# A change to a kernel

A Trainium2 kernel in raw Bass. Each change is traced through the code before it is run; then its result is given, and at the end why.

## The inputs

The reference program's inputs, by name, type and shape:

~~~text
L0_attn_x: float32 [4, 1024, 128]
L0_attn_w_in: float32 [128, 128]
L0_attn_log_lambda: float32 [128]
L0_attn_w_out: float32 [128, 128]
L0_attn_D_skip: float32 [128]
L0_attn_ln1_g: float32 [128]
L0_attn_ln1_b: float32 [128]
L0_attn_ln2_g: float32 [128]
L0_attn_ln2_b: float32 [128]
L0_attn_w1: float32 [256, 128]
L0_attn_b1: float32 [256]
L0_attn_w2: float32 [128, 256]
L0_attn_b2: float32 [128]
L0_ffn_router_w: float32 [128, 64]
L0_ffn_shared_gate_w: float32 [128, 64]
L0_ffn_shared_up_w: float32 [128, 64]
L0_ffn_shared_down_w: float32 [64, 128]
L0_ffn_expert_gate_k: float32 [64, 128, 64]
L0_ffn_expert_up_k: float32 [64, 128, 64]
L0_ffn_expert_down_k: float32 [64, 64, 128]
L1_ffn_router_w: float32 [32, 128]
L1_ffn_router_bias: float32 [32]
L1_ffn_gate_w: float32 [32, 128, 128]
L1_ffn_up_w: float32 [32, 128, 128]
L1_ffn_down_w: float32 [32, 128, 128]
L1_ffn_sgate_w: float32 [512, 128]
L1_ffn_sup_w: float32 [512, 128]
L1_ffn_sdown_w: float32 [128, 512]
~~~

## The kernel

This version passes the check below. Parts that the changes do not touch are left out, as marked.

~~~python
import concourse.bass as bass
from concourse import mybir
from contextlib import ExitStack
P = 128
SEQS, T, D = 4, 1024, 128
CH = 512
NT = CH // P
HALVES = T // CH
CHUNKS = SEQS * HALVES
TILES = SEQS * T // P
E0, I0 = 64, 64
E1 = 32
M0 = E0 * I0 // P
M1 = E1
U0 = M0 + 1
U1 = M1 + 4
HEADS, HD = 16, 8
HG = HEADS // 4
# ... lines 19 to 24 stand in the diff
V_END = 9
S_IN, S_OUT, S_W1, S_W2, S_R0, S_R1 = 0, 128, 256, 512, 768, 832
S_END = 864
# ... lines 28 to 38 left out
def order1(half):
    entries, s, total = [], 0, len(STEPS[half]) + TAIL
    for t in range(U1):
        if t < HG:
            entries.append(("stack", t))
        entries.append(("unit", t))
        while s < total and s * (U1 - 3) < (t - 1) * total:
# ... lines 46 to 52 left out
ORDER0 = [("unit", t) for t in range(U0)]
class Beside:
    def __init__(self, parts=iter(())):
        self.parts = parts
        self.due = next(parts, None)
    def after(self, unit):
        while self.due is not None and self.due <= unit:
            self.due = next(self.parts, None)
def two_layers(nc, x, weights0, weights1, small, vectors, bias1, constants, x1, out):
    F, R, I = mybir.dt.float32, mybir.dt.float32r, mybir.dt.int32
    ALU, ACT, AX = mybir.AluOpType, mybir.ActivationFunctionType, mybir.AxisListType
    ctx = ExitStack()
    with ctx:
        def sb(name, shape, dt=F):
# ... lines 67 to 69 left out
        x_ln = sb("x_ln", [P, NT, D])
        x_res = sb("x_res", [P, NT, D])
        w_hi = sb("w_hi", [P, U1, 3, P], R)
        w_lo = sb("w_lo", [P, U1, 3, P], R)
        stage = sb("stage", [P, RING, 3 * P])
# ... lines 75 to 79 left out
        router_hi = sb("router_hi", [P, E0 + E1], R)
        router_lo = sb("router_lo", [P, E0 + E1], R)
        onehot1 = sb("onehot1", [2 * E1, E1], R)
        sel = sb("sel", [P, 4, P], R)
        sel0_keys = sb("sel0_keys", [P, E0 * I0], R)
        sel0 = sel0_keys
# ... lines 86 to 92 left out
        x2 = x2_flat.rearrange("p (t d) -> p t d", t=NT)
        prob = work[:, :].rearrange("p (a j t) -> p a j t", a=2, j=4)
        values = sb("values", [P, HALVES * NT, HEADS, VW])
        xn = sb("xn", [P, NT, D])
        rows = sb("rows", [P, NT, D])
# ... lines 98 to 103 left out
        cst = sb("cst", [P, C_SEL])
# ... lines 105 to 113 left out
        aff = sb("aff", [P, NT, E0])
        scores1 = sb("scores1", [P, NT, E1 + 4])
        picked = sb("picked", [P, NT, E0])
# ... lines 117 to 119 left out
        ident = cst[:, C_ID:C_ID + P]
        ps = ctx.enter_context(nc.psum_tensor("ps", [P, 8, 512], F))
# ... lines 122 to 124 left out
        whi_done = [sem("whi_done0"), sem("whi_done1")]
        wlo_done = [sem("wlo_done0"), sem("wlo_done1")]
        setup_act, setup_dve = sem("setup_act"), sem("setup_dve")
        v_step = sem("v_step")
        waited_dve, waited_pool, waited_sp = map(sem, ("waited_dve", "waited_pool", "waited_sp"))
        names = ("norm_done xn_done pe_xt xhi_done xlo_done pe_logits pe_mask mask_rows mask_done "
                 "y_done pe_gt x_new").split()
        L = [{n: sem(f"{n}{i}") for n in names} for i in range(2)]
        unit = "pe_g pe_u pe_m gate_act gate_done prod_done hid_done hhi_done hlo_done pe_down".split()
        N = [{n: sem(f"{n}{i}") for n in unit} for i in range(2)]
        u0_done, pe_ut, u_done, pe_up, v_done, y_scan = map(sem, "u0_done pe_ut u_done pe_up v_done y_scan".split())
        pe_z, z_done, pe_zt, h0_done, pe_ht, h_done = map(sem, "pe_z z_done pe_zt h0_done pe_ht h_done".split())
        pe_f, relu_done, pe_z2, z2_done, pe_z2t, s_done = map(sem, "pe_f relu_done pe_z2 z2_done pe_z2t s_done".split())
        aff_exp = sem("aff_exp")
        logit_done, score_exp, val_done, y_tanh = map(sem, "logit_done score_exp val_done y_tanh".split())
# ... lines 140 to 142 left out
        def nth(b, half, per_chunk, k):
            return b * (HALVES * per_chunk) + (half * per_chunk + k)
# ... lines 145 to 148 left out
        def causal_after(half, s):
            before = 2 * sum(diagonal(0, k) for _, k in STEPS[0]) * half
            return before + 2 * sum(diagonal(half, k) for _, k in STEPS[half][:s + 1])
# ... lines 152 to 154 left out
        UNITS, MASKED, ORDER = (U0, U1), (M0, M1), ((ORDER0, ORDER0), ORDER1)
        def slot(layer, half, t):
            return (half * UNITS[layer] + t) % 2
        STAGE_USES = [(U0 + RING - 1 - r) // RING for r in range(RING)]
        def staged(layer, t):
            r = (t + layer * U0) % RING
            return r, 16 * (t // RING + 1) if not layer else 16 * ((t + U0) // RING + 1)
        block = ctx.enter_context(nc.Block())
        @block.sync
        def _(sp):
            def tiles(dram, b, half):
# ... lines 166 to 173 stand in the diff
                        sp.wait_ge(wlo_done[0], U0 - RING + t + 1)
                    r, _ = staged(layer, t)
                    sp.dma_start(stage[:, r, :], src[t, :, :]).then_inc(s_stage[r], 16)
# ... lines 177 to 179 left out
            def load_res(src, b, half):
                sp.dma_start(x_res[:, :, :], tiles(src, b, half)).then_inc(s_xres, 16)
            def next_ln(layer, b, half, src, next_b, next_half):
                wait_alone(L[layer]["xn_done"], nth(b, half, 1, 1))
                load_ln(src, next_b, next_half)
            def store(layer, b, half, dst):
                wait_alone(L[layer]["x_new"], nth(b, half, 1, 1))
                sp.dma_start(tiles(dst, b, half), x_res[:, :, :]).then_inc(s_store[layer], 16)
# ... lines 188 to 194 stand in the diff
                    load_res(src, b, 1)
                    next_ln(layer, b + 1, 0, src, b + 1, 1)
                    store(layer, b, 1, dst)
                    load_res(src, b + 1, 0)
                last_loads()
                store(layer, SEQS - 1, 0, dst)
                load_res(src, SEQS - 1, 1)
                units()
                store(layer, SEQS - 1, 1, dst)
            sp.dma_start(cst[:, :], constants[:, 0:C_SEL]).then_inc(s_small, 16)
            load_ln(x, 0, 0)
            sp.dma_start(vec[:, :], vectors).then_inc(s_small, 16)
# ... lines 207 to 214 stand in the diff
            act.wait_ge(s_small, 80)
            nc.scalar.activation(lam[:, 0:1], vec[:, V_LL:V_LL + 1], ACT.Exp, scale=-1.0).then_inc(setup_act, 1)
            nc.scalar.activation(sel[:, :, :].rearrange("p a b -> p (a b)"), sel_raw[:, :], ACT.Copy).then_inc(setup_act, 1)
            nc.scalar.activation(onehot1[:, :], cst[0:2 * E1, C_OH1:C_OH1 + E1], ACT.Copy).then_inc(setup_act, 1)
            def split_hi(layer, t):
                r, count = staged(layer, t)
                act.wait_ge(s_stage[r], count)
                if layer and t < U0:
# ... lines 223 to 228 stand in the diff
                                                scale=rstd[:, 1, t:t + 1])
                last.then_inc(done, 1)
            def prelude0(b, half):
                c = L[0]
                def at(k, per=1):
                    return nth(b, half, per, k)
# ... lines 235 to 273 stand in the diff
                c = L[1]
                def at(k, per=1):
                    return nth(b, half, per, k)
                yield 6
                act.wait_ge(c["norm_done"], at(1))
                normalise(x_ln, xn, c["xn_done"])
                yield 8
                act.wait_ge(c["pe_xt"], at(1))
                nc.scalar.activation(x_hi[:, half, :], ps[:, A_BANK, :], ACT.Copy).then_inc(c["xhi_done"], 1)
                yield 15
                act.wait_ge(logit_done, at(1))
                nc.scalar.activation(aff[:, :, 0:E1], aff[:, :, 0:E1], ACT.Exp).then_inc(score_exp, 1)
# ... lines 286 to 292 stand in the diff
                    act.wait_ge(n["hid_done"], nth(b, half, units, t + 1))
                    if not first or t >= 2:
                        act.wait_ge(n["pe_down"], nth(b, half, units, t - 1))
# ... lines 296 to 302 left out
                for kind, t in ORDER[layer][half]:
                    if kind == "unit":
                        a = slot(layer, half, t)
                        act.wait_ge(n["pe_g"], nth(b, half, units, t + 1))
                        if not first or t >= 2:
                            act.wait_ge(n["hid_done"], nth(b, half, units, t - 1))
                        nc.scalar.activation(gate[:, a, :], ps[:, 2 * pair_of(layer, half, kind, t), :],
                                             ACT.Tanh if layer else ACT.Silu,
                                             scale=0.5 if layer else 1.0).then_inc(n["gate_act"], 1)
                        if not first or t >= 1:
                            hi(t - 1)
# ... lines 314 to 321 stand in the diff
                                             ACT.Copy).then_inc(q_done, 1)
                    elif t < len(STEPS[half]):
                        step, c0 = STEP0[half] + t, first_col(half, STEPS[half][t][1])
                        for p in range(2):
                            act.wait_ge(pe_s, b * (2 * ALL_STEPS) + 2 * step + p + 1)
                            if (not first or t >= 2) and p == 0:
                                act.wait_ge(pe_pv, b * ALL_STEPS + step - 1)
                            bank = 2 * pair_of(layer, half, kind, t, p)
                            nc.scalar.activation(prob[:, step % 2, 2 * p:2 * p + 2, c0:CH], ps[:, bank:bank + 2, c0:CH],
                                                 ACT.Exp, scale=HD ** -0.5).then_inc(exp_done, 1)
                if final:
# ... lines 333 to 349 stand in the diff
            chunk(1, SEQS - 1, 1, Beside(), final=True)
        @block.vector
        def _(dve):
# ... lines 353 to 360 left out
            def norm(src, done, first, second, third):
                yield first
                for t in range(NT):
                    last = nc.vector.bn_stats(stats[:, t, :], src[:, t, :])
                link_alone(last)
                for t in range(NT):
                    last = nc.vector.bn_aggr(mv[:, t, :], stats[:, t, :])
                link(last)
                link(nc.vector.tensor_scalar(var[:, :], mv[:, :, 1], LN_EPS, None, ALU.add))
                yield second
                link(nc.vector.tensor_scalar(rstd[:, 0, :].bitcast(I), var[:, :].bitcast(I), -0.5, 1597463007.0,
                                             ALU.mult, ALU.add))
                for i in range(3):
                    y, y2 = rstd[:, i % 2, :], rstd[:, (i + 1) % 2, :]
                    link(nc.vector.tensor_tensor(newton[:, :], y, y, ALU.mult))
                    if i == 1:
                        yield third
                    link(nc.vector.scalar_tensor_tensor(out=newton[:, :], in0=newton[:, :], scalar=-0.5, in1=var[:, :],
                                                        op0=ALU.mult, op1=ALU.mult))
                    link(nc.vector.scalar_tensor_tensor(out=y2, in0=newton[:, :], scalar=1.5, in1=y,
                                                        op0=ALU.add, op1=ALU.mult))
                nc.vector.scalar_tensor_tensor(out=shift[:, :], in0=mv[:, :, 0], scalar=-1.0, in1=rstd[:, 1, :],
                                               op0=ALU.mult, op1=ALU.mult).then_inc(done, 1)
            def spread(a, n):
                return a.unsqueeze(2).to_broadcast([P, NT, n])
            def bank_rows(bank):
                return ps[:, bank, :].rearrange("p (t d) -> p t d", t=NT)
            def mask_rows(neg, experts, c):
# ... lines 389 to 391 left out
                nc.vector.tensor_tensor(msk[:, :, experts:2 * experts], neg, msk[:, :, 0:experts],
                                        ALU.subtract).then_inc(c["mask_rows"], 1)
            def prelude0(b, half):
                c = L[0]
# ... lines 396 to 453 stand in the diff
                c = L[1]
                def at(k, per=1):
# ... lines 456 to 462 stand in the diff
                                        ALU.subtract).then_inc(c["xlo_done"], 1)
                yield 14
                dve.wait_ge(c["pe_logits"], at(1))
                lg = aff[:, :, 0:E1]
                link(nc.vector.tensor_tensor(lg, ps[:, A_BANK, 0:NT * E1].rearrange("p (t e) -> p t e", t=NT),
                                             bias_sb[:, :].unsqueeze(1).to_broadcast([P, NT, E1]), ALU.add))
                link(nc.vector.tensor_reduce(rsum[:, 0, :], lg, AX.X, ALU.max))
                nc.vector.tensor_tensor(lg, lg, spread(rsum[:, 0, :], E1), ALU.subtract).then_inc(logit_done, 1)
                yield 15
                dve.wait_ge(score_exp, at(1))
                link(nc.vector.tensor_reduce(rsum[:, 0, :], lg, AX.X, ALU.add))
                link(nc.vector.reciprocal(rsum[:, 1, :], rsum[:, 0, :]))
                link_alone(nc.vector.tensor_tensor(scores1[:, :, 0:E1], lg, spread(rsum[:, 1, :], E1), ALU.mult))
                yield 16
                for t in range(NT):
                    last = nc.vector.max(top8[:, t, :], scores1[:, t, 0:E1])
                link(last)
                link_alone(nc.vector.memset(top8[:, :, 4:8], -1.0))
                yield 17
                for t in range(NT):
                    last = nc.vector.match_replace(aff[:, t, 0:E1 + 4], top8[:, t, :], scores1[:, t, :], -2.0)
                link(last)
                yield 18
                pk = picked[:, :, 0:E1]
                link(nc.vector.scalar_tensor_tensor(out=pk, in0=aff[:, :, 0:E1], scalar=0.0, in1=scores1[:, :, 0:E1],
                                                    op0=ALU.max, op1=ALU.subtract))
                link(nc.vector.tensor_reduce(rsum[:, 0, :], pk, AX.X, ALU.add))
# ... lines 490 to 502 stand in the diff
                    nc.vector.scalar_tensor_tensor(out=g_t[:, :], in0=g_t[:, :], scalar=1.0, in1=ps[:, Y_BANK, :],
                                                   op0=ALU.add, op1=ALU.mult).then_inc(c["y_done"], 1)
                def residual(k):
                    dve.wait_ge(c["pe_gt"], nth(b, half, 1, k))
                    dve.wait_ge(s_xres, 16 * nth(b, half, 1, k + layer * CHUNKS))
                    link(nc.vector.scalar_tensor_tensor(
                        out=rows[:, :, :].rearrange("p t d -> p (t d)"),
                        in0=s_rows[:, half if k else 1 - half, :, :].rearrange("p t d -> p (t d)"), scalar=0.5 if layer else 1.0,
                        in1=ps[:, A_BANK, :], op0=ALU.mult, op1=ALU.mult))
                    nc.vector.tensor_tensor(x_res[:, :, :], x_res[:, :, :], rows[:, :, :], ALU.add).then_inc(c["x_new"], 1)
                def hidden(t):
                    a = slot(layer, half, t)
                    bank = 2 * pair_of(layer, half, "unit", t)
# ... lines 516 to 526 left out
                    if not first or t >= 2:
                        dve.wait_ge(n["hlo_done"], nth(b, half, units, t - 1))
                    other = ps[:, M_BANK if t < masked else bank + 1, :]
                    if layer:
                        ins = nc.vector.scalar_tensor_tensor(out=hd, in0=g, scalar=0.5, in1=other, op0=ALU.mult, op1=ALU.mult)
# ... lines 532 to 551 stand in the diff
                                              ps[:, 2 * pair_of(layer, half, kind, t) + 1, :]).then_inc(k_done, 1)
                    else:
                        if last_of_group(half, t - 1):
                            dve.wait_ge(pe_pv, b * ALL_STEPS + STEP0[half] + t)
                            nc.vector.tensor_copy(heads_out[:, :], ps[:, O_BANK, :]).then_inc(o_done, 1)
                        if last_of_group(half, t - 3):
# ... lines 558 to 560 left out
                            link(nc.vector.reciprocal(rden[:, :, :], o[:, :, :, HD]))
                            nc.vector.tensor_tensor(
                                s_rows[:, half, :, g * 32:(g + 1) * 32].rearrange("p t (j c) -> p t j c", j=4),
                                o[:, :, :, 0:HD], rden[:, :, :].unsqueeze(3).to_broadcast([P, NT, 4, HD]),
                                ALU.mult).then_inc(so_done, 1)
                if final:
# ... lines 567 to 569 left out
                beside.after(units)
            dve.wait_ge(s_small, 80)
            nc.vector.memset(scores1[:, :, E1:E1 + 4], -1.0)
            nc.vector.memset(values[:, :, :, HD:VW], 1.0)
# ... lines 574 to 586 stand in the diff
                    state.update(n=before, b=b * per_sequence)
                    chunk(layer, b, 1, Beside(pre(b + 1, 0)))
                    chunk(layer, b + 1, 0, Beside(pre(b + 1, 1)))
                if state["n"] - before != per_sequence:
                    raise ValueError(f"layer {layer}: {state['n'] - before} steps a sequence")
# ... lines 592 to 601 stand in the diff
        def _(pool):
            def chunk(layer, b, half, first=False, final=False):
                n, units = N[layer], UNITS[layer]
                def lo(t):
                    a = slot(layer, half, t)
                    pool.wait_ge(n["hhi_done"], nth(b, half, units, t + 1))
                    if not first or t >= 2:
                        pool.wait_ge(n["pe_down"], nth(b, half, units, t - 1))
# ... lines 610 to 617 stand in the diff
                            pool.wait_ge(exp_done, b * (2 * ALL_STEPS) + 2 * step + p + 1)
                            pool.sem_inc(waited_pool, 1)
                            part = prob[:, step % 2, 2 * p:2 * p + 2, c0:c0 + P]
                            nc.gpsimd.affine_select(out=part, in_=part, compare_op=ALU.is_ge, fill=0.0, base=0,
                                                    pattern=[[0, 2], [1, P]], channel_multiplier=-1)\
# ... lines 623 to 633 stand in the diff
                    chunk(layer, b, 1)
                    chunk(layer, b + 1, 0)
                chunk(layer, SEQS - 1, 1, final=True)
        @block.tensor
        def _(pe):
            mm = nc.tensor.matmul
            def transposes(bank, src, done):
                for t in range(NT):
                    last = nc.tensor.transpose(ps[:, bank, t * P:(t + 1) * P], src(t), ident)
# ... lines 643 to 660 left out
                a_read[:] = [reader]
            def prelude0(b, half):
# ... lines 663 to 709 stand in the diff
                c = L[1]
                def at(k, per=1):
                    return nth(b, half, per, k)
                yield 7
                pe.wait_ge(c["xn_done"], at(1))
                use_a((c["xlo_done"], at(1)))
                transposes(A_BANK, lambda t: xn[:, t, :], c["pe_xt"])
                yield 14
                use_a((logit_done, at(1)))
                logits(E1, E0, half).then_inc(c["pe_logits"], 1)
                yield 21
                pe.wait_ge(c["mask_rows"], at(1))
                use_a((c["mask_done"], at(1)))
                transposes(A_BANK, lambda t: msk[:, t, :], c["pe_mask"])
            def pair_readers(layer, b, half):
                n = N[layer]
                for kind, t in ORDER[layer][half]:
                    if kind == "unit":
                        yield ((n["prod_done"], nth(b, half, MASKED[layer], t + 1)) if t < MASKED[layer] else
                               (n["hid_done"], nth(b, half, UNITS[layer], t + 1)),)
                    elif kind == "stack":
# ... lines 731 to 734 left out
            def chunk(layer, b, half, beside, first=False, final=False):
                n, c, units, masked = N[layer], L[layer], UNITS[layer], MASKED[layer]
                before = [()] * 2 if first else list(pair_readers(layer, *((b, 0) if half else (b - 1, 1))))[-2:]
                readers = iter(before + list(pair_readers(layer, b, half)))
                def pair(kind, t, p=0):
                    for waited in next(readers):
                        pe.wait_ge(*waited)
                    return 2 * pair_of(layer, half, kind, t, p)
                def down(t):
                    a, w = slot(layer, half, t), t % units
                    pe.wait_ge(n["hlo_done"], nth(b, half, units, t + 1))
                    split3(ps[:, Y_BANK, :], w_hi[:, w, 2, :], w_lo[:, w, 2, :], h_hi[:, a, :], h_lo[:, a, :],
# ... lines 747 to 751 left out
                    pe.wait_ge(c["y_done"], nth(b, half, 1, k))
                    transposes(A_BANK, lambda t: g_t[:, t * P:(t + 1) * P], c["pe_gt"])
# ... lines 754 to 759 stand in the diff
                    if k == 0 and g > 0:
                        pe.wait_ge(o_done, nth(b, half, HG, g))
                    for j in range(4):
                        last = mm(ps[32 * j:32 * j + VW, O_BANK, c0:CH], values[:, k, 4 * g + j, :],
                                  prob[:, step % 2, j, c0:CH], start=k == 0, stop=k == NT * (half + 1) - 1)
                    last.then_inc(pe_pv, 1)
                def rest_of_unit(t):
                    if t == 2 and not first:
                        pe.wait_ge(c["y_done"], nth(b, half, 1, 0))
                    if t >= 2 or not first:
                        down(t - 2)
                    if t < masked:
                        if t == 0:
                            pe.wait_ge(c["mask_done"], nth(b, half, 1, 1))
                        if not first or t >= 1:
                            pe.wait_ge(n["hid_done"], nth(b, half, units, t))
                        if layer == 0:
                            last = mm(ps[:, M_BANK, :], sel0[:, t * P:(t + 1) * P], mask_t[:, half, :], start=True, stop=True)
                        else:
                            last = mm(ps[:, M_BANK, :], onehot1[:, t:t + 1].to_broadcast([2 * E1, P]),
                                      mask_t[0:2 * E1, half, :], start=True, stop=True)
                        last.then_inc(n["pe_m"], 1)
                    if t == 2 and not first:
                        gate_rows(0)
                    beside.after(t)
                xh, xl = x_hi[:, half, :], x_lo[:, half, :]
                rest = None
                for kind, t in ORDER[layer][half]:
                    if rest is not None and (kind != "step" or t >= len(STEPS[half])):
                        rest_of_unit(rest)
                        rest = None
                    if kind == "unit":
                        if first:
                            pe.wait_ge(wlo_done[layer], t + 1)
                        bank = pair(kind, t)
                        split3(ps[:, bank, :], w_hi[:, t, 0, :], w_lo[:, t, 0, :], xh, xl, True, True).then_inc(n["pe_g"], 1)
# ... lines 796 to 803 stand in the diff
                            mm(ps[:, bank + which, :], sel[r, 2 * which, :], xh[r, :], start=True, stop=False)
                            last = mm(ps[:, bank + which, :], sel[r, 2 * which + 1, :], xl[r, :], start=False, stop=True)
                        last.then_inc(pe_stack, 1)
                    else:
                        if t < len(STEPS[half]):
# ... lines 809 to 813 left out
                            for p in range(2):
                                if p == 1:
                                    if rest is not None:
# ... lines 817 to 820 left out
                                bank = pair(kind, t, p)
# ... lines 822 to 833 left out
                if rest is not None:
                    rest_of_unit(rest)
                if final:
                    down(units - 2)
                    down(units - 1)
# ... lines 839 to 846 stand in the diff
                chunk(0, b + 1, 0, Beside(prelude0(b + 1, 1)))
            a_read[:] = [(L[0]["x_new"], CHUNKS - 1)]
            chunk(0, SEQS - 1, 1, Beside(prelude1(0, 0)), final=True)
            pe.wait_ge(setup_act, 3)
            a_read.clear()
            chunk(1, 0, 0, Beside(prelude1(0, 1)), first=True)
            with pe.Fori(0, SEQS - 1) as b:
                chunk(1, b, 1, Beside(prelude1(b + 1, 0)))
                chunk(1, b + 1, 0, Beside(prelude1(b + 1, 1)))
            chunk(1, SEQS - 1, 1, Beside(), final=True)
def _pairs():
    table = {}
    for layer, orders in enumerate(((ORDER0, ORDER0), ORDER1)):
        i = 0
        for half, order in enumerate(orders):
            for kind, t in order:
                uses = 0 if kind == "step" and t >= len(STEPS[half]) else 2 if kind == "step" else 1
                for p in range(uses):
                    table[layer, half, kind, t, p] = i % 2
# ... lines 866 to 869 left out
def pair_of(layer, half, kind, t, p=0):
    return PAIRS[layer, half, kind, t, p]
# ... lines 872 to 879 left out
def _constants():
# ... lines 881 to 884 left out
    c[k, C_OH0 + k % E0] = 1.0
# ... lines 886 to 891 left out
def kernel(**inputs):
    import numpy as np
    import concourse.bacc as bacc
    from concourse.bass_utils import run_bass_kernel_spmd
    a = {k: np.asarray(v) for k, v in inputs.items()}
    def pairs(w):
        return w.reshape(M0, 2, P, I0).transpose(0, 2, 1, 3).reshape(M0, P, P)
# ... lines 899 to 901 left out
    ], U0)
    S = U1 - M1
# ... lines 904 to 907 left out
    ], U1)
# ... lines 909 to 915 left out
    arrays = {
        "x_dram": a["L0_attn_x"].reshape(SEQS * T, D), "weights0_dram": w0, "weights1_dram": w1,
# ... lines 918 to 922 left out
    args = [nc.dram_tensor(k, v.shape, mybir.dt.from_np(v.dtype), kind="ExternalInput").ap() for k, v in arrays.items()]
    out = nc.dram_tensor("out_dram", (SEQS * T, D), mybir.dt.float32, kind="ExternalOutput").ap()
    x1 = nc.dram_tensor("x1_dram", (SEQS * T, D), mybir.dt.float32, kind="Internal").ap()
    two_layers(nc, *args, x1, out)
    r = run_bass_kernel_spmd(nc, [arrays], core_ids=[0])
    return r.results[0]["out_dram"].reshape(SEQS, T, D)
~~~

## The check

Each version is built for the chip and then run in the instruction-level simulator with its race detector on. The run must end, and the outputs must be finite and agree with the reference within bounds. A version can fail by a data race, a semaphore race, a deadlock, NaN or inf, wrong values, a read of memory that it has not written, or a refusal by the build. The simulator fills memory that was never written with NaN and refuses most reads of bytes that still belong to an earlier tile.

## Change 1, to the kernel above

~~~diff
--- before.py
+++ after.py
@@ -19,6 +19,7 @@
 VW = HD + 1
 LN_EPS = 1e-5
 RING = 4
+AHEAD = 12
 C_ID, C_OH0, C_OH1, C_SEL = 0, 128, 192, 224
 C_END = 224 + 4 * P
 V_LL, V_D, V_G1, V_B1, V_G2, V_B2, V_FB, V_B = 0, 1, 2, 3, 4, 5, 6, 8
@@ -166,8 +167,8 @@
                 return dram.rearrange("(t p) d -> p t d", p=P)[:, bass.ds(b * (2 * NT) + half * NT, NT), :]
             def load_ln(src, b, half):
                 sp.dma_start(x_ln[:, :, :], tiles(src, b, half)).then_inc(s_xln, 16)
-            def load_units(layer, src):
-                for t in range(UNITS[layer]):
+            def load_units(layer, src, first=0, end=None):
+                for t in range(first, end or UNITS[layer]):
                     if t >= RING:
                         sp.wait_ge(wlo_done[layer], t - RING + 1)
                     elif layer:
@@ -188,7 +189,6 @@
                 wait_alone(s_store[layer], 16 * nth(b, half, 1, 1))
             def rows(layer, src, dst, last_loads, units):
                 load_res(src, 0, 0)
-                next_ln(layer, 0, 0, src, 0, 1)
                 with sp.Fori(0, SEQS - 1) as b:
                     next_ln(layer, b, 1, src, b + 1, 0)
                     store(layer, b, 0, dst)
@@ -207,8 +207,11 @@
             sp.dma_start(sel_raw[:, :], constants[:, C_SEL:C_END]).then_inc(s_small, 16)
             sp.dma_start(small_sb[:, :], small).then_inc(s_small, 16)
             sp.dma_start(bias_sb[:, :], bias1.partition_broadcast(P)).then_inc(s_small, 16)
-            load_units(0, weights0)
+            load_units(0, weights0, 0, AHEAD)
+            next_ln(0, 0, 0, x, 0, 1)
+            load_units(0, weights0, AHEAD)
             rows(0, x, x1, lambda: next_ln(0, SEQS - 1, 1, x1, 0, 0), lambda: load_units(1, weights1))
+            next_ln(1, 0, 0, x1, 0, 1)
             rows(1, x1, out, lambda: None, lambda: None)
         @block.scalar
         def _(act):
@@ -223,6 +226,8 @@
                     act.wait_ge(N[0]["pe_down"], nth(SEQS - 1, 1, U0, t + 1))
                 nc.scalar.activation(w_hi[:, t, :, :].rearrange("p a b -> p (a b)"), stage[:, r, :],
                                      ACT.Copy).then_inc(whi_done[layer], 1)
+            def splits(layer, ahead):
+                return lambda t: split_hi(layer, t + ahead) if 0 <= t + ahead < UNITS[layer] else None
             def normalise(src, dst, done):
                 for t in range(NT):
                     last = nc.scalar.activation(dst[:, t, :], src[:, t, :], ACT.Identity, bias=shift[:, t:t + 1],
@@ -235,39 +240,39 @@
                 yield 3
                 act.wait_ge(c["norm_done"], at(1, 3))
                 normalise(x_ln, xn, c["xn_done"])
-                yield 6
+                yield 7
                 act.wait_ge(c["pe_xt"], at(1))
                 nc.scalar.activation(x_hi[:, half, :], ps[:, A_BANK, :], ACT.Copy).then_inc(c["xhi_done"], 1)
-                yield 8
+                yield 9
                 act.wait_ge(c["norm_done"], at(2, 3))
                 normalise(xn, rows, u0_done)
-                yield 9
+                yield 10
                 act.wait_ge(c["pe_logits"], at(1))
                 nc.scalar.activation(aff[:, :, :].rearrange("p t e -> p (t e)"), ps[:, A_BANK, 0:NT * E0], ACT.Exp,
                                      scale=-1.0).then_inc(aff_exp, 1)
-                yield 10
+                yield 11
                 act.wait_ge(pe_ut, at(1))
                 nc.scalar.activation(u_t, ps[:, B_BANK, :], ACT.Identity, bias=vec[:, V_B1:V_B1 + 1],
                                      scale=vec[:, V_G1:V_G1 + 1]).then_inc(u_done, 1)
-                yield 12
+                yield 13
                 act.wait_ge(pe_up, at(1))
                 nc.scalar.activation(v_t, ps[:, A_BANK, :], ACT.Copy, scale=lam[:, 2:3]).then_inc(v_done, 1)
-                yield 20
+                yield 21
                 act.wait_ge(c["norm_done"], at(3, 3))
                 normalise(x2, rows, h0_done)
-                yield 22
+                yield 23
                 act.wait_ge(pe_ht, at(1))
                 nc.scalar.activation(v_t, ps[:, B_BANK, :], ACT.Identity, bias=vec[:, V_B2:V_B2 + 1],
                                      scale=vec[:, V_G2:V_G2 + 1]).then_inc(h_done, 1)
-                yield 23
+                yield 25
                 act.wait_ge(c["pe_mask"], at(1))
                 nc.scalar.activation(mask_t[:, half, :], ps[:, A_BANK, :], ACT.Copy).then_inc(c["mask_done"], 1)
-                yield 25
+                yield 27
                 for i, bank in enumerate((A_BANK, B_BANK)):
                     act.wait_ge(pe_f, at(i + 1, 2))
                     nc.scalar.activation(relu[:, i, :], ps[:, bank, :], ACT.Relu,
                                          bias=vec[:, V_FB + i:V_FB + i + 1]).then_inc(relu_done, 1)
-                yield 27
+                yield 29
                 act.wait_ge(pe_z2, at(1))
                 nc.scalar.activation(z_t, ps[:, A_BANK, :], ACT.Identity, bias=vec[:, V_B:V_B + 1]).then_inc(z2_done, 1)
             def prelude1(b, half):
@@ -286,7 +291,7 @@
                 yield 22
                 act.wait_ge(c["pe_mask"], at(1))
                 nc.scalar.activation(mask_t[0:2 * E1, half, :], ps[0:2 * E1, A_BANK, :], ACT.Copy).then_inc(c["mask_done"], 1)
-            def chunk(layer, b, half, beside, first=False, final=False, next_weights=False):
+            def chunk(layer, b, half, beside, first=False, final=False, split=None):
                 n, c, units = N[layer], L[layer], UNITS[layer]
                 def hi(t):
                     a = slot(layer, half, t)
@@ -314,8 +319,8 @@
                         if not first and t == 1:
                             experts_out(0)
                         beside.after(t)
-                        if next_weights and t >= 3:
-                            split_hi(1, t - 3)
+                        if split is not None:
+                            split(t)
                     elif kind == "stack":
                         act.wait_ge(pe_stack, nth(b, half, HG, t + 1))
                         nc.scalar.activation(q_stack[:, t, :], ps[:, 2 * pair_of(layer, half, kind, t), :],
@@ -333,17 +338,17 @@
                     hi(units - 1)
                     experts_out(1)
                 beside.after(units)
-            for t in range(U0):
+            first_prelude = Beside(prelude0(0, 0))
+            for t in range(AHEAD):
                 split_hi(0, t)
-            Beside(prelude0(0, 0)).after(U0)
-            chunk(0, 0, 0, Beside(prelude0(0, 1)), first=True)
+                first_prelude.after(3 * t)
+            first_prelude.after(U0)
+            chunk(0, 0, 0, Beside(prelude0(0, 1)), first=True, split=splits(0, AHEAD))
             with act.Fori(0, SEQS - 1) as b:
                 chunk(0, b, 1, Beside(prelude0(b + 1, 0)))
                 chunk(0, b + 1, 0, Beside(prelude0(b + 1, 1)))
-            chunk(0, SEQS - 1, 1, Beside(prelude1(0, 0)), final=True, next_weights=True)
-            for t in range(U0 - 3, U1):
-                split_hi(1, t)
-            chunk(1, 0, 0, Beside(prelude1(0, 1)), first=True)
+            chunk(0, SEQS - 1, 1, Beside(prelude1(0, 0)), final=True, split=splits(1, -6))
+            chunk(1, 0, 0, Beside(prelude1(0, 1)), first=True, split=splits(1, U0 - 6))
             with act.Fori(0, SEQS - 1) as b:
                 chunk(1, b, 1, Beside(prelude1(b + 1, 0)))
                 chunk(1, b + 1, 0, Beside(prelude1(b + 1, 1)))
@@ -396,58 +401,58 @@
                 def at(k, per=1):
                     return nth(b, half, per, k)
                 def ln2():
-                    yield 4
+                    yield 5
                     dve.wait_ge(c["xn_done"], at(1))
-                    yield from norm(xn, c["norm_done"], 4, 5, 7)
+                    yield from norm(xn, c["norm_done"], 5, 6, 8)
                 yield 0
                 dve.wait_ge(s_xln, 16 * at(1))
                 yield from norm(x_ln, c["norm_done"], 0, 1, 2)
                 second = Beside(ln2())
-                yield 4
-                second.after(4)
                 yield 5
                 second.after(5)
                 yield 6
+                second.after(6)
+                yield 7
                 dve.wait_ge(c["xhi_done"], at(1))
                 nc.vector.tensor_tensor(x_lo[:, half, :], ps[:, A_BANK, :], x_hi[:, half, :].bitcast(F),
                                         ALU.subtract).then_inc(c["xlo_done"], 1)
-                yield 7
-                second.after(7)
-                yield 9
+                yield 8
+                second.after(8)
+                yield 10
                 dve.wait_ge(aff_exp, at(1))
                 link(nc.vector.tensor_scalar(picked[:, :, :], aff[:, :, :], 1.0, None, ALU.add))
-                yield 10
+                yield 11
                 link_alone(nc.vector.reciprocal(aff[:, :, :], picked[:, :, :]))
-                yield 11
+                yield 12
                 for t in range(NT):
                     last = nc.vector.max(top8[:, t, :], aff[:, t, :])
                 link_alone(last)
-                yield 12
+                yield 13
                 dve.wait_ge(v_done, at(1))
                 if half:
                     link(nc.vector.tensor_copy(carry[:, :], y_t[:, CH - 1:CH]))
                 nc.vector.tensor_tensor_scan(y_t, lam[:, 0:1].to_broadcast([P, CH]), v_t,
                                              carry[:, 0:1] if half else 0.0, ALU.mult, ALU.add).then_inc(y_scan, 1)
-                yield 13
+                yield 14
                 for t in range(NT):
                     last = nc.vector.match_replace(picked[:, t, :], top8[:, t, :], aff[:, t, :], -1.0)
                 link(last)
-                yield 14
+                yield 15
                 dve.wait_ge(pe_z, at(1))
                 nc.vector.scalar_tensor_tensor(out=z_t, in0=u_t, scalar=vec[:, V_D:V_D + 1], in1=ps[:, B_BANK, :],
                                                op0=ALU.mult, op1=ALU.add).then_inc(z_done, 1)
-                yield 15
+                yield 16
                 link(nc.vector.scalar_tensor_tensor(out=picked[:, :, :], in0=picked[:, :, :], scalar=0.0,
                                                     in1=aff[:, :, :], op0=ALU.max, op1=ALU.subtract))
                 link(nc.vector.tensor_reduce(rsum[:, 0, :], picked[:, :, :], AX.X, ALU.add))
                 link(nc.vector.tensor_scalar(rsum[:, 1, :], rsum[:, 0, :], -1e-9, None, ALU.add))
-                yield 16
+                yield 17
                 dve.wait_ge(pe_zt, at(1))
                 link(nc.vector.tensor_tensor(x2, xn[:, :, :], bank_rows(A_BANK), ALU.add))
-                yield from norm(x2, c["norm_done"], 17, 18, 19)
-                yield 20
+                yield from norm(x2, c["norm_done"], 18, 19, 20)
+                yield 22
                 mask_rows(picked[:, :, :], E0, c)
-                yield 28
+                yield 30
                 dve.wait_ge(pe_z2t, at(1))
                 nc.vector.tensor_tensor(s_rows[:, half, :, :], x2, bank_rows(B_BANK), ALU.add).then_inc(s_done, 1)
             def prelude1(b, half):
@@ -456,7 +461,7 @@
                     return nth(b, half, per, k)
                 yield 3
                 dve.wait_ge(s_xln, 16 * at(1 + CHUNKS))
-                yield from norm(x_ln, c["norm_done"], 3, 4, 5)
+                yield from norm(x_ln, c["norm_done"], 4, 5, 6)
                 yield 8
                 dve.wait_ge(c["xhi_done"], at(1))
                 nc.vector.tensor_tensor(x_lo[:, half, :], ps[:, A_BANK, :], x_hi[:, half, :].bitcast(F),
@@ -490,13 +495,18 @@
                 link(nc.vector.tensor_scalar(rsum[:, 1, :], rsum[:, 0, :], -1e-12, None, ALU.min))
                 yield 19
                 mask_rows(pk, E1, c)
-            def split_lo(layer, t):
-                dve.wait_ge(whi_done[layer], t + 1)
-                r, _ = staged(layer, t)
-                nc.vector.tensor_tensor(w_lo[:, t, :, :].rearrange("p a b -> p (a b)"), stage[:, r, :],
-                                        w_hi[:, t, :, :].rearrange("p a b -> p (a b)").bitcast(F),
-                                        ALU.subtract).then_inc(wlo_done[layer], 1)
-            def chunk(layer, b, half, beside, first=False, final=False, next_weights=False):
+            def splits(ahead):
+                def split(t):
+                    t += ahead
+                    if not 0 <= t < U1:
+                        return
+                    dve.wait_ge(whi_done[1], t + 1)
+                    r, _ = staged(1, t)
+                    nc.vector.tensor_tensor(w_lo[:, t, :, :].rearrange("p a b -> p (a b)"), stage[:, r, :],
+                                            w_hi[:, t, :, :].rearrange("p a b -> p (a b)").bitcast(F),
+                                            ALU.subtract).then_inc(wlo_done[1], 1)
+                return split
+            def chunk(layer, b, half, beside, first=False, final=False, split=None):
                 n, c, units, masked = N[layer], L[layer], UNITS[layer], MASKED[layer]
                 def experts_out(k):
                     dve.wait_ge(y_tanh, nth(b, half, 1, k))
@@ -532,20 +542,20 @@
                     else:
                         ins = nc.vector.tensor_tensor(hd, g, other, ALU.mult)
                     ins.then_inc(n["hid_done"], 1)
-                if layer:
-                    dve.wait_ge(c["xn_done"], nth(b, half, 1, 1))
-                    nc.vector.tensor_copy(values[:, half * NT:(half + 1) * NT, :, 0:HD],
-                                          xn[:, :, :].rearrange("p t (h c) -> p t h c", c=HD)).then_inc(val_done, 1)
                 for kind, t in ORDER[layer][half]:
                     if kind == "unit":
                         hidden(t)
+                        if layer and t == 0:
+                            dve.wait_ge(c["xn_done"], nth(b, half, 1, 1))
+                            nc.vector.tensor_copy(values[:, half * NT:(half + 1) * NT, :, 0:HD],
+                                                  xn[:, :, :].rearrange("p t (h c) -> p t h c", c=HD)).then_inc(val_done, 1)
                         if layer and not first and t == 1:
                             experts_out(0)
-                        if not first and t == 3:
+                        if not first and t == (3 if layer else 4):
                             residual(0)
                         beside.after(t)
-                        if next_weights and t >= 4:
-                            split_lo(1, t - 4)
+                        if split is not None:
+                            split(t)
                     elif kind == "stack":
                         dve.wait_ge(pe_stack, nth(b, half, HG, t + 1))
                         nc.vector.tensor_copy(k_stack[:, t, half * CH:(half + 1) * CH],
@@ -574,13 +584,15 @@
             link(nc.vector.tensor_copy(router_hi[:, :], small_sb[:, S_R0:S_END]))
             nc.vector.tensor_tensor(router_lo[:, :], small_sb[:, S_R0:S_END], router_hi[:, :].bitcast(F),
                                     ALU.subtract).then_inc(setup_dve, 1)
-            nc.vector.tensor_copy(sel0[:, :].rearrange("p (e i) -> p e i", e=E0),
-                                  cst[:, C_OH0:C_OH0 + E0].unsqueeze(2).to_broadcast([P, E0, I0])).then_inc(setup_dve, 1)
             dve.wait_ge(setup_act, 1)
             link(nc.vector.tensor_scalar(lam[:, 1:2], lam[:, 0:1], 1.0, None, ALU.add))
             link(nc.vector.reciprocal(lam[:, 0:1], lam[:, 1:2]))
             nc.vector.tensor_scalar(lam[:, 2:3], lam[:, 0:1], -1.0, 1.0, ALU.mult, ALU.add).then_inc(setup_dve, 1)
-            Beside(prelude0(0, 0)).after(U0)
+            first_prelude = Beside(prelude0(0, 0))
+            first_prelude.after(8)
+            nc.vector.tensor_copy(sel0[:, :].rearrange("p (e i) -> p e i", e=E0),
+                                  cst[:, C_OH0:C_OH0 + E0].unsqueeze(2).to_broadcast([P, E0, I0])).then_inc(setup_dve, 1)
+            first_prelude.after(U0)
             def inner(layer, per_sequence, pre):
                 before = state["n"]
                 with dve.Fori(0, SEQS - 1) as b:
@@ -592,10 +604,8 @@
                 state.update(n=before + (SEQS - 1) * per_sequence, b=0)
             chunk(0, 0, 0, Beside(prelude0(0, 1)), first=True)
             inner(0, V0_STEPS, prelude0)
-            chunk(0, SEQS - 1, 1, Beside(prelude1(0, 0)), final=True, next_weights=True)
-            for t in range(U0 - 4, U1):
-                split_lo(1, t)
-            chunk(1, 0, 0, Beside(prelude1(0, 1)), first=True)
+            chunk(0, SEQS - 1, 1, Beside(prelude1(0, 0)), final=True, split=splits(-7))
+            chunk(1, 0, 0, Beside(prelude1(0, 1)), first=True, split=splits(U0 - 7))
             inner(1, V1_STEPS, prelude1)
             chunk(1, SEQS - 1, 1, Beside(), final=True)
         @block.gpsimd
@@ -610,8 +620,11 @@
                     nc.gpsimd.tensor_tensor(h_lo[:, a, :], hid[:, a, :], h_hi[:, a, :].bitcast(F),
                                             ALU.subtract).then_inc(n["hlo_done"], 1)
                 for kind, t in ORDER[layer][half]:
-                    if kind == "unit" and (not first or t >= 1):
-                        lo(t - 1)
+                    if kind == "unit":
+                        if not first or t >= 1:
+                            lo(t - 1)
+                        if layer == 0 and first and t + AHEAD < U0:
+                            split_lo(t + AHEAD)
                     elif kind == "step" and t < len(STEPS[half]) and diagonal(half, STEPS[half][t][1]):
                         step, c0 = STEP0[half] + t, first_col(half, STEPS[half][t][1])
                         for p in range(2):
@@ -623,11 +636,13 @@
                                 .then_inc(causal_done, 1)
                 if final:
                     lo(units - 1)
-            for t in range(U0):
+            def split_lo(t):
                 pool.wait_ge(whi_done[0], t + 1)
                 nc.gpsimd.tensor_tensor(w_lo[:, t, :, :].rearrange("p a b -> p (a b)"), stage[:, t % RING, :],
                                         w_hi[:, t, :, :].rearrange("p a b -> p (a b)").bitcast(F),
                                         ALU.subtract).then_inc(wlo_done[0], 1)
+            for t in range(AHEAD):
+                split_lo(t)
             for layer in range(2):
                 chunk(layer, 0, 0, first=True)
                 with pool.Fori(0, SEQS - 1) as b:
@@ -663,47 +678,47 @@
                 c = L[0]
                 def at(k, per=1):
                     return nth(b, half, per, k)
-                yield 5
+                yield 6
                 pe.wait_ge(c["xn_done"], at(1))
                 x_new = nth(b, half, 1, -1)
                 if not isinstance(x_new, int) or x_new > 0:
                     pe.wait_ge(c["x_new"], x_new)
                 transposes(A_BANK, lambda t: xn[:, t, :], c["pe_xt"])
-                yield 8
+                yield 9
                 pe.wait_ge(c["xlo_done"], at(1))
                 logits(E0, 0, half).then_inc(c["pe_logits"], 1)
-                yield 9
+                yield 10
                 pe.wait_ge(u0_done, at(1))
                 transposes(B_BANK, lambda t: rows[:, t, :], pe_ut)
-                yield 11
+                yield 12
                 pe.wait_ge(aff_exp, at(1))
                 pe.wait_ge(u_done, at(1))
                 mm(ps[:, A_BANK, :], small_sb[:, S_IN:S_IN + P], u_t, start=True, stop=True).then_inc(pe_up, 1)
-                yield 14
+                yield 15
                 pe.wait_ge(y_scan, at(1))
                 mm(ps[:, B_BANK, :], small_sb[:, S_OUT:S_OUT + P], y_t, start=True, stop=True).then_inc(pe_z, 1)
-                yield 16
+                yield 17
                 pe.wait_ge(z_done, at(1))
                 transposes(A_BANK, lambda t: z_t[:, t * P:(t + 1) * P], pe_zt)
-                yield 21
+                yield 22
                 pe.wait_ge(h0_done, at(1))
                 transposes(B_BANK, lambda t: rows[:, t, :], pe_ht)
-                yield 22
+                yield 24
                 pe.wait_ge(c["mask_rows"], at(1))
                 transposes(A_BANK, lambda t: msk[:, t, :], c["pe_mask"])
-                yield 24
+                yield 26
                 pe.wait_ge(c["mask_done"], at(1))
                 pe.wait_ge(h_done, at(1))
                 for i, bank in enumerate((A_BANK, B_BANK)):
                     mm(ps[:, bank, :], small_sb[:, S_W1 + i * P:S_W1 + (i + 1) * P], v_t,
                        start=True, stop=True).then_inc(pe_f, 1)
-                yield 26
+                yield 28
                 pe.wait_ge(relu_done, at(2, 2))
                 for i in range(2):
                     last = mm(ps[:, A_BANK, :], small_sb[:, S_W2 + i * P:S_W2 + (i + 1) * P], relu[:, i, :],
                               start=i == 0, stop=i == 1)
                 last.then_inc(pe_z2, 1)
-                yield 28
+                yield 30
                 pe.wait_ge(z2_done, at(1))
                 transposes(B_BANK, lambda t: z_t[:, t * P:(t + 1) * P], pe_z2t)
             def prelude1(b, half):
@@ -754,6 +769,8 @@
                 def values_product(s):
                     g, k = STEPS[half][s]
                     step, c0 = STEP0[half] + s, first_col(half, k)
+                    if s == 0:
+                        pe.wait_ge(val_done, nth(b, half, 1, 1))
                     pe.wait_ge(exp_done, b * (2 * ALL_STEPS) + 2 * step + 2)
                     if diagonal(half, k):
                         pe.wait_ge(causal_done, b * ALL_CAUSAL + causal_after(half, s))
@@ -796,8 +813,6 @@
                         split3(ps[:, bank + 1, :], w_hi[:, t, 1, :], w_lo[:, t, 1, :], xh, xl, True, True).then_inc(n["pe_u"], 1)
                         rest = t
                     elif kind == "stack":
-                        if t == 0:
-                            pe.wait_ge(val_done, nth(b, half, 1, 1))
                         bank = pair(kind, t)
                         r = slice(32 * t, 32 * t + 32)
                         for which in range(2):
@@ -839,8 +854,9 @@
                     gate_rows(1)
                 beside.after(units)
             pe.wait_ge(s_small, 80)
+            pe.wait_ge(setup_dve, 2)
+            Beside(prelude0(0, 0)).after(U0)
             pe.wait_ge(setup_dve, 3)
-            Beside(prelude0(0, 0)).after(U0)
             chunk(0, 0, 0, Beside(prelude0(0, 1)), first=True)
             with pe.Fori(0, SEQS - 1) as b:
                 chunk(0, b, 1, Beside(prelude0(b + 1, 0)))
~~~

### Trace

1. The hunks in order.
 - Constants: `AHEAD = 12`.
 - SP: `load_units` takes a range. The layer-0 load is cut at 12 with `next_ln(0, 0, 0, x, 0, 1)` between the parts. `next_ln` leaves the head of `rows`, and `next_ln(1, 0, 0, x1, 0, 1)` stands after `rows(0, ...)` (`stage`, `x_ln`, `s_xln`, `wlo_done`).
 - ACT: `splits` helper, yields of `prelude0` renumbered, `split_hi` spread over the units of three chunks, first prelude interleaved with 12 splits (`w_hi`, `whi_done`).
 - DVE: yields renumbered, norm of `prelude1` at 4, 5, 6, `splits` for layer 1 (`w_lo`, `wlo_done[1]`), the `values` copy after `hidden(0)`, `residual(0)` of layer 0 at t == 4, the `sel0` copy later (`setup_dve`).
 - Pool: `split_lo` for 12 units ahead, the rest inside the first layer-0 chunk.
 - PE: yields renumbered, `val_done` wait moved to `values_product(0)`, two `setup_dve` waits.

2. Sizes. `E0 * I0 // P` is 64*64/128 = 32, so M0 = 32, U0 = 33, U1 = 32 + 4 = 36. CHUNKS = 4*2 = 8. No buffer grows.

3. Setup on PE. Is `setup_dve` 2 enough for the first prelude? The DVE order is now router_lo (1), lam (2), sel0 (3). The prelude needs the routers and, through ACT, `lam[:, 2:3]`; ACT reads it only after `pe_up`, which PE signals after its wait on 2. `sel0` is first read by the mask product in the chunk, after `pe.wait_ge(setup_dve, 3)`. Closed.

4. First prelude against the first splits. ACT runs `split_hi(0, t)` then `first_prelude.after(3 * t)`. At t = 1 it waits for `norm_done` 1, which DVE gives in `first_prelude.after(8)`, needing only `x_ln` and setup. At t = 3 (limit 9) it waits for `pe_xt` and then `norm_done` 2; DVE reaches ln2 at 5 to 8 and its `xhi_done` wait at 7, which ACT gives at 7. At t = 4 it waits for `pe_logits`, needing `xlo_done` from DVE yield 7. The chain moves on. SP loads 0 to 11 need at most `wlo_done[0]` 8, which Pool supplies from `whi_done` 8.

5. Remaining layer-0 units. SP waits for `xn_done` 1, then loads 12 to 32. ACT in chunk (0,0,0) splits t+12, Pool likewise for t = 0 to 20. PE unit 12 needs `wlo_done[0]` 13, which Pool gives at unit 0; unit 32 needs 33, given at Pool unit 20. SP's last load needs 29, given at Pool unit 16. The second half's `x_ln` is already issued before load 12, so DVE's `prelude0(0, 1)` does not wait on these loads. Closed.

6. `residual(0)` at t == 4. It reads A_BANK after `pe_gt`. The next PE write of A_BANK is at yield 6 behind `pe.wait_ge(c["x_new"], x_new)`. ACT's rewrite of `rows` follows the second `norm_done`, which DVE gives at yield 8, after the residual. PE at 6 needs DVE only at unit 4. Closed.

7. The `values` copy. Its input `xn` is rewritten by ACT at yield 6 behind `norm_done`, produced by DVE after the copy. Its reader waits: `if s == 0: pe.wait_ge(val_done, ...)`. In `order1`, at t = 1 the condition is 0 < 0, so the first step comes after unit 2, by which point PE has issued unit 0, on which `hidden(0)` depends. No cycle there.

8. Layer-1 weight splits, counted. In chunk (0, 3, 1) DVE has `splits(-7)`: t = 7 gives unit 0, t = 20 gives 13, t = 32 gives 25. So `wlo_done[1]` is 26 when that chunk ends. ACT with -6 has reached unit 26. In chunk (1,0,0) DVE has `splits(U0 - 7)`, ahead 26: t = 0 gives unit 26 (count 27), t = 1 count 28, t = 2 count 29, t = 3 would give 30, t = 9 gives 36. Does PE get its weights in time? Unit 0 needs 1 and unit 26 needs 27. Yes, provided DVE can advance.

9. What does SP need meanwhile? `units()` of `rows(0, ...)` is `lambda: load_units(1, weights1)`, all 36 units in one Python-unrolled run. Each t >= 4 stands behind `sp.wait_ge(wlo_done[layer], t - RING + 1)`: t = 32 needs 29, t = 33 needs 30, t = 35 needs 32. Only after t = 35 does SP go on to `store(layer, SEQS - 1, 1, dst)` and then to `next_ln(1, 0, 0, x1, 0, 1)`. So SP passes this block only after DVE reaches `split(5)` of chunk (1,0,0).

10. Does DVE need that later SP work before `split(5)`? Chunk (1,0,0) carries `Beside(prelude1(0, 1))`. Its DVE generator begins `yield 3` and then `dve.wait_ge(s_xln, 16 * at(1 + CHUNKS))`. With `nth` = b*2 + half + k, at(9) = 0 + 1 + 9 = 10, so the wait is for 160.

11. Loads of `x_ln`, counted in SP order: `load_ln(x, 0, 0)` is 1; `next_ln(0, 0, 0, ...)` is 2; three trips of two in the loop of `rows(0)` reach 8; `last_loads()` is 9; `next_ln(1, 0, 0, x1, 0, 1)` is 10. The tenth is exactly the DMA behind all 36 weight loads. The other nine give 144.

12. Order inside one DVE unit: `beside.after(t)` stands before `if split is not None: split(t)`. `Beside.after(3)` has due 3 <= 3, so it runs the wait on `s_xln` at unit 3, with `wlo_done[1]` at 29. SP has issued t = 32 at most and waits at t = 33 for 30. DVE waits for 160, which SP issues only past t = 35. Could another engine raise `wlo_done[1]`? Pool's `split_lo` increments `wlo_done[0]` only, and the layer-1 increment is in DVE's `split`. Neither wait can be met. The old code ran every remaining `split_lo(1, t)` before chunk (1,0,0), which is why the wait at 3 was harmless there.

13. Does a hidden line break the cycle? The bodies of the load loop, of `splits` and of `prelude1`'s opening are printed; the left-out SP lines 177 to 179 follow the weight DMA and could add a wait helper, not remove the printed wait at t = 33. Two engines' instruction streams synchronise only through semaphores, as the Trainium skill's architecture page says, so each stands at its wait.

14. Weight reuse on the way there: ACT waits for `N[0]["pe_down"]` of unit t before overwriting `w_hi`, and DVE's `w_lo` write follows `whi_done[1]`. No earlier data race shows in the printed lines.

15. Weighing: the certain fault, on every schedule, is the cycle at unit 3 of the first layer-1 chunk: DVE on `s_xln` 160, SP on `wlo_done[1]` 30. Layer 0 should run through before it, and the other moved accesses closed. The forecast is a hang.

Verdict before the run: it deadlocks (chance of passing: 3 in 100).

### Result

The version deadlocked.

~~~text
DeadlockException: Deadlock detected!
simulate(): machine quiescent with 17 timeline(s) still parked — deadlock:
  Core 0: SP waits for DVE, DVE waits for SP.
  The program has branches, so an instruction said to be still to come may never run.
  Core 0: SP is stuck at I-265 (DMACopy, kernel.py:177): wlo_done1 (Sem112) is 29 and must be >= 30. DVE I-5773 (TensorTensor, kernel.py:505) would add 1, but comes 1 instruction after I-5772, where DVE is stuck; 6 more instructions would add to it.
  Core 0: DVE is stuck at I-5772 (EventSemaphore, just before kernel.py:505): s_xln (Sem101) is 144 and must be >= 160. SP I-277 (DMACopy, kernel.py:169) would add 16, but comes 7 instructions after I-265, where SP is stuck; 2 more instructions would add to it.
  Core 0: PL is stuck at I-8509 (EventSemaphore, just before kernel.py:620): hhi_done1 (Sem160) is 4 and must be >= 5. ACT I-1691 (Activa
~~~

## Trying a fix

Step 12 found this cycle: wlo_done1 stands at 29 and SP needs 30 for load 33, while DVE needs s_xln at 160 and holds 144. The tenth `x_ln` load, which SP would issue at I-277, stands behind load 35. It belongs among the weight loads.

~~~diff
--- before.py
+++ after.py
@@ -211,6 +211,9 @@
             next_ln(0, 0, 0, x, 0, 1)
             load_units(0, weights0, AHEAD)
-            rows(0, x, x1, lambda: next_ln(0, SEQS - 1, 1, x1, 0, 0), lambda: load_units(1, weights1))
-            next_ln(1, 0, 0, x1, 0, 1)
+            def units_and_ln():
+                load_units(1, weights1, 0, AHEAD)
+                next_ln(1, 0, 0, x1, 0, 1)
+                load_units(1, weights1, AHEAD)
+            rows(0, x, x1, lambda: next_ln(0, SEQS - 1, 1, x1, 0, 0), units_and_ln)
             rows(1, x1, out, lambda: None, lambda: None)
         @block.scalar
~~~

Load 11 needs `wlo_done[1]` at 8, given at unit 14 of the last layer-0 chunk. ACT gives `xn_done` there at unit 6, before its first layer-1 split, so no new cycle arises. That wait also orders the reload after the readers of `x_ln` and the count of 144; the source rows were stored earlier. Counts stay the same. The main risk is a fault in layer 1 that the hang hid. Chance of passing: 86 in 100.

The patched version passed the check.

The run confirms that with the tenth `x_ln` load between loads 11 and 12 both layers finish; the patched version was not run on a chip. It cures the cycle and keeps the spread splits. Loads 12 to 35 now also follow `xn_done` of unit 6, but load 11 already waits for unit 14, so this holds nothing back. By the printed waits, any cut before load 33 would also break the cycle. Both this and the order of the reload of `x_ln` read `wait_alone`, whose body is left out, as a wait for the count that it is given.

## Why change 1 failed

The deciding rule, from the code, is that two engines can never move on when each one's blocked wait needs an increment that stands later in the other's own stream. Before the change, DVE made every remaining `split_lo(1, t)` ahead of the first layer-1 chunk, so SP passed its weight loads first. A chip would hang: the Trainium skill's page on hangs names unsatisfiable semaphore waits as a cause (not run).

The trace in hindsight. Step 12 decided it: it set `beside.after(t)` before `split(t)` at unit 3 and, with the count of step 11, named the values that the message repeats. Steps 8 to 11 hold: 26 splits by the end of the layer-0 chunk, 29 after unit 2, and nine earlier `x_ln` loads. Step 13 left open what follows the weight DMA; the result settles that nothing there breaks the cycle. Step 7 relies on `order1`, whose tail is left out. The failing run reached unit 3 of layer 1, so layer 0 and the first splits, closed in steps 3 to 6, did not block. The patched version passed, which bears out step 7 and the no-race reading of step 14.

To carry over. When work that frees a buffer is spread out, as the weight splits are here, list what the loading engine issues behind its paced loads. Then check whether the engine that frees the buffer waits, directly or through another engine, for any of it before the work that those loads need.
